# A change to a kernel

A Trainium2 kernel in raw Bass. Each change is traced through the code before it is run; then its result is given, and at the end why.

## The inputs

The reference program's inputs, by name, type and shape:

~~~text
L0_attn_x: float32 [4, 1024, 128]
L0_attn_log_A_real: float32 [128, 64]
L0_attn_A_imag: float32 [128, 64]
L0_attn_C_re: float32 [128, 64]
L0_attn_C_im: float32 [128, 64]
L0_attn_log_dt: float32 [128]
L0_attn_D: float32 [128]
L0_attn_ln_w: float32 [128]
L0_attn_ln_b: float32 [128]
L0_ffn_Wg: float32 [8, 128]
L0_ffn_W1: float32 [8, 341, 128]
L0_ffn_W2: float32 [8, 341, 128]
L0_ffn_W3: float32 [8, 128, 341]
L1_attn_W_query: float32 [128, 128]
L1_attn_W_key: float32 [128, 128]
L1_attn_W_value: float32 [128, 128]
L1_ffn_Wg: float32 [128, 8]
L1_ffn_bg: float32 [8]
L1_ffn_Wt: float32 [128, 1]
L1_ffn_bt: float32 [1]
L1_ffn_W1: float32 [8, 128, 512]
L1_ffn_b1: float32 [8, 512]
L1_ffn_W2: float32 [8, 512, 128]
L1_ffn_b2: float32 [8, 128]
~~~

## The kernel

This version passes the check below. Parts that the changes do not touch are left out, as marked.

~~~python
import math
from contextlib import ExitStack
import numpy as np
import concourse.bass as bass
from concourse import mybir
F32 = mybir.dt.float32
F32R = mybir.dt.float32r
ALU = mybir.AluOpType
ACT = mybir.ActivationFunctionType
AX = mybir.AxisListType
B, L, H = 4, 1024, 128
N = 64
P = 128
G = L // P
W = B * P
E = 8
# ... lines 17 to 22 left out
T = G * B
# ... lines 24 to 27 left out
SURE_CHUNKS = 3 + 2 * MIN_PAIRS
assert NC % 2 == 1
# ... lines 30 to 38 stand in the diff
POSITION_BANK = (0, 1, 2, 3, 4, 5, 7, 3)
BATCHES = ((0, 1), (1, 2), (2, 4), (4, 6), (6, G))
MAGIC_ROOT = 1597463007.0
RW = P + 1
SCALE = float(1.0 / np.sqrt(np.float32(H)))
LO = 32
NB = 10
HH = H // 2
CH = 16
HC = HH // 2
LEAD = G - 1
KC = HH // CH
HG = 4
C = 512
CT = C // P
M = C // P
HM = M // 2
HF = C // 2
# ... lines 57 to 60 left out
INV_2PI_HI = float(np.round(INV_2PI * 2 ** 14) / 2 ** 14)
# ... lines 62 to 64 left out
class Tally:
    def __init__(self, sem):
        self.sem, self.n = sem, 0
    def mark(self, instruction):
        instruction.then_inc(self.sem, 1)
# ... lines 70 to 76 stand in the diff
            return ctx.enter_context(nc.sbuf_tensor(name, shape, dt))
        def sem(name):
            return ctx.enter_context(nc.semaphore(name))
# ... lines 80 to 89 left out
        acc = sb("acc", [P, G, W])
# ... lines 91 to 96 left out
        ident = sb("ident", [P, P])
# ... lines 98 to 106 left out
        def tmp(name, shape, dt=F32):
            return phase.enter_context(nc.sbuf_tensor(name, shape, dt))
# ... lines 109 to 112 left out
        consts = tmp("consts", [P, LO + NB + E + E * E])
        count_up = consts[:, 0:LO]
        base_lags = consts[:, LO:LO + NB]
        rev = consts[:, LO + NB:LO + NB + E]
        upto = consts[:, LO + NB + E:].rearrange("p (e f) -> p e f", e=E)
        wg0_sb = tmp("wg0_sb", [P, E])
        wg0_centred = tmp("wg0_centred", [P, E])
        small = tmp("small", [P, 4, HH])
        ks = tmp("ks", [P, 24, HH])
        exp2 = tmp("exp2", [P, 2 * HH], mybir.dt.int32)
        th_hi = tmp("th_hi", [P, HH], F32R)
# ... lines 124 to 132 left out
        base = tmp("base", [P, 7, NB, HH])
        low = tmp("low", [P, 2, HH, LO])
        high = tmp("high", [P, 2, HH, LO])
        half_way = tmp("half_way", [P, 8, HC, LO // 2])
# ... lines 137 to 142 left out
        counts = ranks_sb[:, PREFIX:].rearrange("p (a t) -> p a t", a=2)
        before = tmp("before", [P, P])
# ... lines 145 to 150 stand in the diff
        w_lo = tmp("w_lo", [P, WCOLS], F32R)
        weights_region, phase = phase, ExitStack()
# ... lines 153 to 163 left out
        z = tmp("z", [P, M, 2, 2, W])
# ... lines 165 to 169 left out
        khat = tmp("khat", [P, M, 4, P])
        khat_region = phase
        k_out = prod.rearrange("p a (i w) -> p (a i) w", w=P)
        blank = prod[:, 4]
# ... lines 174 to 180 stand in the diff
        phase = ExitStack()
        xt1_hi = tmp("xt1_hi", [P, G, W], F32R)
# ... lines 183 to 213 left out
        attended_t = acc[:, G - 1, 0:2 * P]
        rows_y = u0_both.rearrange("p (s k b h) -> p s k b h", s=2, k=2, b=B)
        xn1_slot = lambda g: g ^ 6
        rows3 = lambda g: xn[:, g * B:(g + 1) * B, 0:P]
        for_batch = lambda a: a.rearrange("p (b h) -> p b h", b=B)
        def group(a, g):
            c, t = divmod(g, CT)
# ... lines 221 to 224 left out
        ps = ctx.enter_context(nc.psum_tensor("ps", [P, 8, W], F32))
# ... lines 226 to 240 left out
        ranked = sem("ranked")
        slots_done = sem("slots_done")
# ... lines 243 to 246 left out
        ident_done = sem("ident_done")
# ... lines 248 to 264 left out
        k_copied = sem("k_copied")
        place_done = sem("place_done")
        w0_hi_done = sem("w0_hi_done")
        w0_lo_done = sem("w0_lo_done")
# ... lines 269 to 272 left out
        w_up_in = [[sem(f"w_up_in{i}_{j}") for j in range(J0)] for i in range(2)]
# ... lines 274 to 295 left out
        k_t_done = sem("k_t_done")
        k_t_copied = sem("k_t_copied")
        khat_mm = sem("khat_mm")
        khat_copied = sem("khat_copied")
        khat_ready = sem("khat_ready")
        fwd0_in = sem("fwd0_in")
        spectra_mm = sem("spectra_mm")
        spectra_copied = sem("spectra_copied")
# ... lines 304 to 359 left out
        block = ctx.enter_context(nc.Block())
        def all_chunks(engine, body):
# ... lines 362 to 365 left out
            engine.wait_ge(slots_done, 2)
# ... lines 367 to 375 left out
        def spectrum(n):
            return n // 8, n // 4 % 2, n // 2 % 2, n % 2
        turn_bank = lambda g: 7 if g in (1, 2, 4, 6) else 6
        is_first = lambda q: isinstance(q, int) and q == 0
# ... lines 380 to 386 stand in the diff
            pieces1.append((w1_1[e], lambda a: a, e * HID1, HID1))
            pieces1.append((w2_1[e].rearrange("(j f) d -> f j d", j=J1), lambda a: a.rearrange("p (j d) -> p j d", j=J1),
                            E * HID1 + e * HID1, HID1))
        def uv_piece(m):
            return divmod(m, 4)
# ... lines 392 to 410 left out
        @block.sync
        def _(sp):
            for g in range(G):
                sp.dma_start(rows3(g), group(x, g)).then_inc(group_in[g], 16)
            sp.dma_start(wqk_sb[:], wqk_t).then_inc(wqk_in, 16)
# ... lines 416 to 419 left out
            for a in range(0, NC, 2):
                b_ = min(a + 2, NC)
# ... lines 422 to 427 stand in the diff
                if e >= 2:
                    sp.wait_ge(w0_lo_done, e - 1)
# ... lines 430 to 435 left out
            for e in range(E):
                sp.wait_ge(w0_lo_done, e + 1)
# ... lines 438 to 440 left out
                if e == 3:
                    for i, row in enumerate((skip, ln_w)):
                        sp.dma_start(vec_rows[:, i], row.partition_broadcast(P)).then_inc(rows_in, 16)
                    sp.dma_start(bias1[:], gate_bias.partition_broadcast(P)).then_inc(rows_in, 16)
                    sp.dma_start(b1_sb[:], b1).then_inc(rows_in, 16)
                    sp.dma_start(b2_sb[:], b2).then_inc(rows_in, 16)
# ... lines 447 to 461 left out
            sp.wait_ge(slots_done, 5)
# ... lines 463 to 467 left out
            for q in range(2):
                e = expert(q)
# ... lines 470 to 476 stand in the diff
            for j in range(2):
                sp.wait_ge(up_done, j + 1)
# ... lines 479 to 484 left out
            def chunk_loads(q, k, s, left, turn):
                if turn == TURNS - 2:
                    sp.wait_ge(products_done, PAIR + 2 * STEPS)
                    sp.dma_start(inv, dft_inv).then_inc(inv_in, 16)
# ... lines 489 to 507 left out
                if isinstance(q, int) and 2 <= q < 2 + G:
                    g = q - 2
                    sp.dma_start(for_batch(acc[:, g]), group(x, g)).then_inc(group_in[g], 16)
# ... lines 511 to 517 left out
            final_chunk, half = all_chunks(sp, chunk_loads)
# ... lines 519 to 521 left out
            sp.wait_ge(y_stored[1], half * 16)
            sp.sem_inc(y_all, 1)
            sp.wait_ge(y_stored[0], half * 16 + 16)
# ... lines 525 to 548 left out
            for k in range(B * G // 2):
                b, t = divmod(2 * k, G)
                c, r = divmod(t // 2, 2)
# ... lines 552 to 555 left out
        @block.gpsimd
        def _(pool):
            nc.gpsimd.memset(ones[:], 1.0).then_inc(ones_done, 1)
            nc.gpsimd.memset(ident[:], 0.0).then_inc(pool_step, 1)
            nc.gpsimd.memset(before[:], 1.0).then_inc(pool_step, 1)
            pool.wait_ge(pool_step, 2)
            nc.gpsimd.affine_select(out=ident[:], in_=ident[:], compare_op=ALU.not_equal, fill=1.0, base=0,
                                    pattern=[[-1, P]], channel_multiplier=1).then_inc(ident_done, 1)
            nc.gpsimd.affine_select(out=before[:], in_=before[:], compare_op=ALU.is_gt, fill=0.0, base=0,
                                    pattern=[[1, P]], channel_multiplier=-1).then_inc(ident_done, 1)
# ... lines 566 to 574 left out
            pool.wait_ge(slots_done, 1)
# ... lines 576 to 602 left out
        @block.scalar
        def _(act_e):
            copy = lambda dst, src: nc.scalar.activation(dst, src, ACT.Copy)
            act_e.dma_start(wg0_sb[:], wg0).then_inc(wg0_in, 16)
            for half in range(2):
                act_e.dma_start(ks[half * N:(half + 1) * N, 0, :],
                                log_dt[half * HH:(half + 1) * HH].partition_broadcast(N)).then_inc(small_in, 16)
            act_e.dma_start(small[:], state_params).then_inc(small_in, 16)
            def root0(half):
                t = slice(half * T // 2, (half + 1) * T // 2)
                act_e.wait_ge(stats_done, half + 1)
# ... lines 614 to 619 left out
                last.then_inc(xn_ready, 1)
            def xt_copy(g):
# ... lines 622 to 630 stand in the diff
                    act_e.wait_ge(w0_stored[e % 2], 16 * (e // 2))
# ... lines 632 to 638 stand in the diff
                act_e.wait_ge(flat_done, g + 1)
                copy(flat[:, g % 2], ps[0:E, 2 + g % 2]).then_inc(flat_copied, 1)
# ... lines 641 to 651 left out
            copy(counts, ps[:, 6, 0:2 * P].rearrange("p (a t) -> p a t", a=2)).then_inc(counts_copied, 1)
# ... lines 653 to 657 left out
            for e in range(2):
                w0_high(e)
# ... lines 660 to 663 left out
            copy(ws_hi[:], ps[:, 4, 0:P]).then_inc(ws_hi_done, 1)
            act_e.wait_ge(ws_in, 32)
            copy(wg1_parts[:, 0], wsmall[:]).then_inc(ws_hi_done, 1)
            for n in range(4):
                spectrum_copy(n)
# ... lines 669 to 672 left out
            for n in range(4, 6):
                spectrum_copy(n)
            for e in range(2, 4):
                w0_high(e)
            act_e.wait_ge(phase_done, 2)
            nc.scalar.activation(base[:, 4], base[:, 0], ACT.Sin, scale=TWO_PI).then_inc(base_done, 1)
# ... lines 679 to 701 stand in the diff
            def gate_half(q, s, j):
                f, r = width0(j), (s + j) % 2
                act_e.wait_ge(up_done, q * J0 + j + 1)
                nc.scalar.activation(act[0:f, r], ps[0:f, r], ACT.Silu).then_inc(act_done, 1)
            def output(q, k, s):
# ... lines 707 to 709 left out
                copy(yo[:, s].rearrange("p t h -> p (t h)"), ps[:, 4 + s]).then_inc(y_copied, 1)
# ... lines 711 to 720 left out
                    weights_high(turn - 1)
            def weights_high(n):
# ... lines 723 to 733 stand in the diff
            gate_half(0, 0, 1)
            input_high(1, 1)
            final_chunk, half = all_chunks(act_e, chunk_act)
            output(final_chunk, half, 0)
            def root(first, end, signal, stats_ready, n):
                t = slice(first * B, end * B)
                act_e.wait_ge(stats_ready, n)
                nc.scalar.activation(mid1[:, 0, t], mid1_mv[:, t, 1], ACT.Sqrt, bias=eps[:, 0:1]).then_inc(signal, 1)
            def normalised(dst, src, g, ready, n, signal):
                act_e.wait_ge(ready, n)
                for b in range(B):
                    t = slice(g * B + b, g * B + b + 1)
                    last = nc.scalar.activation(dst[:, b], src[:, b], ACT.Identity, bias=mid1[:, 2, t], scale=mid1[:, 0, t])
                last.then_inc(signal, 1)
            def pair_normalised(i):
                for g in (2 * i, 2 * i + 1):
                    normalised(rows3(g), for_batch(ps[:, POSITION_BANK[g]]), g, norm1_ready, i + 1, norm1_done)
            def gate_tanh(batch):
                t = slice(BATCHES[batch][0] * B, BATCHES[batch][1] * B)
                act_e.wait_ge(gate_soft, batch + 1)
                nc.scalar.activation(gl[:, t, 0:E + 1], gl[:, t, 0:E + 1], ACT.Tanh, scale=0.5).then_inc(gate_tanh_done, 1)
            for i in range(G // 2):
                if i == 2:
                    act_e.wait_ge(norm1_done, 1)
                    root(0, 1, root2_done, mid_stats2, 1)
                    normalised(for_batch(xn1[:, xn1_slot(0)]), rows3(0), 0, norm2_ready, 1, xn1_done)
# ... lines 760 to 763 left out
                if i == 2:
                    act_e.wait_ge(xt1_done, 1)
                    copy(xt1_hi[:, 0], ps[:, 6]).then_inc(xt1_hi_done, 1)
# ... lines 767 to 771 left out
            def u_high(m):
                b, i = uv_piece(m)
                act_e.wait_ge(uv_mm, 2 * b + i + 1)
                copy(u_dst(m, u_hi), ps[:, 7]).then_inc(uv_hi_done, 1)
            def v_high(m):
                copy(v_dst(m, v_hi), v_src(m)).then_inc(uv_hi_done, 1)
# ... lines 778 to 797 left out
            def turned_high(n):
                for a in range(2):
                    act_e.wait_ge(pt_done, 2 * n + a + 1)
                    copy(turned_dst(pt_hi, n, a), turned_src(a)).then_inc(pt_hi_done, 1)
# ... lines 802 to 805 left out
            def attended(k):
                act_e.wait_ge(pv_done, k + 1)
                copy(attended_t, ps[:, 6, 0:2 * P]).then_inc(pv_copied, 1)
# ... lines 809 to 822 left out
        @block.vector
        def _(dve):
# ... lines 825 to 853 left out
            def scale0(half):
                t = slice(half * T // 2, (half + 1) * T // 2)
                dve.wait_ge(root_done, half + 1)
# ... lines 857 to 859 left out
            X, NN, R, PP = pair(1), pair(5), pair(7), pair(9)
# ... lines 861 to 957 left out
            dve.wait_ge(ident_done, 2)
# ... lines 959 to 990 left out
            dve.wait_ge(ranked, 1)
# ... lines 992 to 1013 left out
            nc.vector.tensor_copy(slot[:], slot_f[:]).then_inc(slots_done, 1)
# ... lines 1015 to 1020 left out
            nc.vector.tensor_copy(pairs[:], R_(3)[:, 0:1]).then_inc(slots_done, 1)
            def chunk_order():
# ... lines 1023 to 1029 left out
                step.mark(nc.vector.reduce_sum(col(1), over[:, 0], AX.X))
                need(v2)
                v = step.mark(nc.vector.reduce_sum(turn, over[:, 1], AX.X))
                v2 = step.mark(nc.vector.reduce_sum(col(2), started.rearrange("p b e -> p (b e)"), AX.X))
# ... lines 1034 to 1047 left out
                step.mark(nc.vector.reduce_sum(place_of, over[:, 1], AX.X))
# ... lines 1049 to 1054 left out
            def chunk_tables():
                dve.wait_ge(order_turned, 1)
                for i, table in enumerate((chunk_at, expert_at, blocks_at)):
                    nc.vector.tensor_copy(table[0:1], ps[0:1, 6, i * NC:(i + 1) * NC]).then_inc(slots_done, 1)
            def w0_low(e):
                dve.wait_ge(w0_hi_done, e + 1)
                tt(wc[:, e % 2, :, 1], wraw[:, e % 2].rearrange("p (j w) -> p j w", j=J0), wc[:, e % 2, :, 0].bitcast(F32), sub).then_inc(w0_lo_done, 1)
# ... lines 1062 to 1070 left out
            def angles():
                k = lambda i: base[:, i]
                col = lambda a: a.unsqueeze(1).broadcast_to((P, NB, HH))
                lag = base_lags.unsqueeze(2).broadcast_to((P, NB, HH))
# ... lines 1075 to 1095 left out
            def doublings(d, levels=range(5)):
                hs = slice(d * HC, (d + 1) * HC)
                re, im, g0, g1 = low[:, 0, hs], low[:, 1, hs], high[:, 0, hs], high[:, 1, hs]
                for n in levels:
                    a, b_ = slice(0, 1 << n), slice(1 << n, 2 << n)
                    wide_ = lambda i, v: base[:, v, i, hs].unsqueeze(2).broadcast_to((P, HC, 1 << n))
                    tmp_ = lambda i: half_way[:, i, :, a]
# ... lines 1103 to 1139 left out
            discretise_rest()
            w0_low(2)
# ... lines 1142 to 1147 stand in the diff
            w0_low(6)
            w0_low(7)
# ... lines 1150 to 1156 left out
                dve.wait_ge(act_done, q * J0 + j + 1)
                tt(hid[0:f, j], act[0:f, r], ps[0:f, 2 + r], mul).then_inc(hid_done, 1)
# ... lines 1159 to 1165 stand in the diff
                        v2 = step.mark(tt(im2, im2, im, sub))
                        need(v1)
# ... lines 1168 to 1170 left out
            def product(i):
                p, j = divmod(i, PAIR)
                t, n = divmod(j, STEPS) if j < 2 * STEPS else (2, j - 2 * STEPS)
                m = p + HM * t
                Z = lambda c, ri: z[:, m, c, ri]
                K_ = lambda kind: khat[:, m, kind].unsqueeze(1).broadcast_to((P, B, P))
# ... lines 1177 to 1180 left out
                if t == 2:
                    c, a = divmod(n, 4)
                    here, there = z[:, p, c, a % 2], z[:, p + HM, c, a % 2]
# ... lines 1184 to 1188 left out
                elif n < 8:
                    ri, kind = factors[n]
                    op = tt(for_batch(T_(n)), for_batch(Z(0, ri)), K_(kind), mul)
# ... lines 1192 to 1196 left out
                elif n < 16:
                    done(10)
                    ri, kind = factors[n - 12]
                    op = tt(for_batch(T_(n - 12)), for_batch(Z(1, ri)), K_(kind), mul)
# ... lines 1201 to 1204 left out
                else:
                    done(n - 1)
                    a = 2 * (n - 18)
# ... lines 1208 to 1214 stand in the diff
                v2 = step.mark(tt(im2, im2, im, sub))
                need(v1)
# ... lines 1217 to 1219 left out
            def khat_parts():
                need(step.n)
                for m in range(M):
                    o_re, o_im = (sub, add) if m in (0, M - 1) else (add, sub)
                    v = step.mark(tt(khat[:, m, 0], khat[:, m, 0], vec_rows[:, 0], add))
                    need(v)
                    tt(khat[:, m, 2], khat[:, m, 2], khat[:, m, 1], o_re).then_inc(khat_ready, 1)
                    tt(khat[:, m, 3], khat[:, m, 3], khat[:, m, 0], o_im).then_inc(khat_ready, 1)
                dve.wait_ge(khat_ready, 2 * M)
# ... lines 1229 to 1246 left out
                    weights_low(turn - 1)
            def weights_low(n):
# ... lines 1249 to 1259 stand in the diff
            dve.wait_ge(rows_in, 80)
            v = step.mark(ts(vec_rows[:, 0], vec_rows[:, 0], 1.0, 1.0 / C, add, mul))
# ... lines 1262 to 1281 left out
            def norm_factors(first, end, root_done_, n, signal):
                t = slice(first * B, end * B)
# ... lines 1284 to 1286 left out
            def residual(g):
                dve.wait_ge(y_done, g + 1)
                moments(for_batch(ps[:, POSITION_BANK[g]]), 0, g, g, mid_stats)
            def pair_factors(i):
                norm_factors(2 * i, 2 * i + 2, root1_done, i + 1, norm1_ready)
            def last_normalised(g):
                dve.wait_ge(norm1_ready, G // 2)
                for b in range(B):
                    t = slice(g * B + b, g * B + b + 1)
# ... lines 1296 to 1310 left out
            def first_sum():
                dve.wait_ge(first_y_in, 16 * 2 * B)
                dve.wait_ge(x1_done, 1)
                for i in range(2):
                    v = add_choice(0, i, for_batch(gate_row1[:, i]))
                    need(step.mark(v))
                moments(rows3(0), 1, 0, 0, mid_stats2)
# ... lines 1318 to 1324 left out
            def scale_rows(g):
# ... lines 1326 to 1329 left out
                tt(rows3(g), rows3(g), vec_rows[:, 1].unsqueeze(1).broadcast_to((P, B, P)), mul).then_inc(scaled_done, 1)
            def layer0_sum(g):
                dve.wait_ge(scaled_done, g + 1)
                dve.wait_ge(group_in[g], 32)
                tt(rows3(g), rows3(g), for_batch(acc[:, g]), add).then_inc(x1_done, 1)
# ... lines 1335 to 1343 left out
            def unit_factors(batch, part_):
                t = slice(BATCHES[batch][0] * B, BATCHES[batch][1] * B)
                var, r, a, c = mid1_mv[:, t, 1], mid1[:, 0, t], mid1[:, 1, t], mid1[:, 2, t]
                need(step.n)
                if part_ == 0:
# ... lines 1349 to 1352 left out
                for _ in range(1 + part_):
# ... lines 1354 to 1359 left out
                if part_ == 1:
                    stt(c, mid1_mv[:, t, 0], -1.0, r, mul, mul).then_inc(norm2_ready, 1)
            def unit_normalise(g, batch):
                dve.wait_ge(norm2_ready, batch + 1)
                for b in range(B):
                    t = slice(g * B + b, g * B + b + 1)
                    last = ts(xn1[:, xn1_slot(g), b * P:(b + 1) * P], xn[:, g * B + b, 0:P], mid1[:, 0, t], mid1[:, 2, t], mul, add)
                last.then_inc(xn1_done, 1)
            def gate_logits(g):
                t = slice(g * B, (g + 1) * B)
# ... lines 1370 to 1374 left out
            def gate_parts(batch):
                t = slice(BATCHES[batch][0] * B, BATCHES[batch][1] * B)
# ... lines 1377 to 1379 left out
            def gate_shift(batch):
                gw, _, s0, _, _, s0_wide, _ = gate_parts(batch)
# ... lines 1382 to 1458 left out
            def add_final(g):
                dve.wait_ge(final_done, g + 1)
                rows_ = xn[:, bass.ds(g * B, B), 0:P]
                tt(rows_, rows_, for_batch(ps[:, 6]), add).then_inc(added_done, 1)
# ... lines 1463 to 1578 left out
            def row_max(n):
                s = n % SM
                dve.wait_ge(s_done, n + 1)
                v = step.mark(nc.vector.reduce_max(sm[:, s, 0:1], ps[:, 2 * (n % 2):2 * (n % 2) + 2].rearrange("p a w -> p (a w)"), AX.X))
                need(v)
                ts(sm[:, s, 1:2], sm[:, s, 0:1], -SCALE, None, mul).then_inc(max_done, 1)
            def hidden1(g):
                for u in range(UN1):
                    e, j = divmod(u, J1)
# ... lines 1588 to 1615 left out
            def attention_sum(k):
# ... lines 1617 to 1620 left out
                for i in range(2):
                    b, t = divmod(2 * k + i, G)
# ... lines 1623 to 1645 left out
        @block.tensor
        def _(pe):
            mm = nc.tensor.matmul
            def three(dst, a_hi, a_lo, b_hi, b_lo, first=True, last=True):
                mm(dst, a_lo, b_hi, start=first, stop=False)
                mm(dst, a_hi, b_lo, start=False, stop=False)
                return mm(dst, a_hi, b_hi, start=False, stop=last)
            pe.wait_ge(ones_done, 1)
            for _ in range(6):
                mm(ps[:, 7, 0:P], ones[:], ones[:], start=True, stop=True)
            pe.wait_ge(ident_done, 1)
            pe.wait_ge(wg0_in, 16)
            mm(ps[:, 4, P:P + E], ones[:], wg0_sb[:], start=True, stop=True).then_inc(wsum_done, 1)
            def flat_logits(g):
# ... lines 1660 to 1662 left out
                mm(ps[0:E, 2 + g % 2], wg0_centred[:], xt[:, g % 2], start=True, stop=True).then_inc(flat_done, 1)
            def logits(g):
                pe.wait_ge(flat_copied, g + 1)
                for b in range(B):
                    o = ps[:, 5, (g * B + b) * E:(g * B + b + 1) * E]
                    last = nc.tensor.transpose(o, flat[:, g % 2, b * P:(b + 1) * P], ident[0:E, 0:E])
                last.then_inc(logits_done, 1)
            for g in range(G):
                pe.wait_ge(group_in[g], 16)
                for b in range(B):
                    last = nc.tensor.transpose(ps[:, g % 2, b * P:(b + 1) * P], xn[:, g * B + b, 0:P], ident[:])
# ... lines 1674 to 1676 left out
                if g == G - 1:
                    pe.wait_ge(wqk_in, 16)
                    mm(ps[:, 4, 0:P], wqk_sb[:, 0], wqk_sb[:, 1], start=True, stop=True).then_inc(qk_mm, 1)
# ... lines 1680 to 1683 left out
            flat_logits(G - 1)
            logits(G - 2)
# ... lines 1686 to 1702 stand in the diff
            chosen = member.rearrange("p t e -> p (t e)")
            for a in range(2):
                last = mm(ps[:, 6, a * P:(a + 1) * P], chosen[:, a * P:(a + 1) * P], ones[:], start=True, stop=True)
            last.then_inc(counted, 1)
            pe.wait_ge(counts_copied, 1)
# ... lines 1708 to 1722 stand in the diff
                    heads = slice(c * CH + i * HG, c * CH + (i + 1) * HG)
                    for part_ in range(2):
                        for half in range(2):
                            states = slice(half * N, (half + 1) * N)
                            factors = (a[states, part_, heads].rearrange("p h l -> p (h l)") for a in (low, high))
                            last = mm(ps[:, k_bank(c) + half, i * P:(i + 1) * P], *factors, start=(part_ == 0), stop=(part_ == 1))
                            if part_ and i == CH // HG - 1:
                                last.then_inc(k_mm_done, 1)
            pe.wait_ge(order_done, 1)
            pe.wait_ge(k_copied, 2 * KC - 2)
# ... lines 1733 to 1759 stand in the diff
                    last = nc.tensor.transpose(ps[:, 6, t * P:(t + 1) * P], xc[:, s, t, 0:P], ident[:])
                last.then_inc(xct_done, 1)
            def up(q, s, j):
                f, r = width0(j), (s + j) % 2
                for bank, col in ((r, 0), (2 + r, P)):
                    last = three(ps[0:f, bank], wc[:, s, j, 0, col:col + f], wc[:, s, j, 1, col:col + f], xct_hi[:, s], xct_lo[:, s])
                last.then_inc(up_done, 1)
            def down(q, k, s, j):
# ... lines 1768 to 1775 left out
                for t in range(4):
                    tokens = slice(t * P, (t + 1) * P)
                    last = mm(ps[:, 4 + s, tokens], hid[0:f, j, tokens], wd[0:f, s, j * P:(j + 1) * P],
# ... lines 1779 to 1781 left out
            def chunk_products(q, k, s, left, turn):
# ... lines 1783 to 1794 left out
                    pe.wait_ge(w_up_in[1 - s][1], (k + s + 1) * 16)
                    up(q + 1, 1 - s, 1)
# ... lines 1797 to 1812 stand in the diff
            final_chunk, _ = all_chunks(pe, chunk_products)
            def logits1(g):
                pe.wait_ge(xt1_lo_done, g + 1)
                for b in range(B):
                    c = slice(b * P, (b + 1) * P)
                    o = ps[:, turn_bank(g), 2 * b * GW:2 * (b + 1) * GW]
                    mm(o, xt1_hi[:, g, c], wg1_parts[:].rearrange("p a e -> p (a e)"), start=True, stop=False)
                    last = mm(o[:, 0:GW], xt1_lo[:, g, c], wg1_parts[:, 0], start=False, stop=True)
                last.then_inc(logits1_done, 1)
            def turn1(g):
# ... lines 1823 to 1825 left out
                for b in range(B):
                    last = nc.tensor.transpose(ps[:, turn_bank(g), b * P:(b + 1) * P], xn1[:, xn1_slot(g), b * P:(b + 1) * P], ident[:])
                last.then_inc(xt1_done, 1)
            def gates_turn(batch):
# ... lines 1830 to 1834 left out
                nc.tensor.transpose(ps[0:end - first, 7, 0:P], flat[:, first:end], ident[:]).then_inc(gates1_turned, 1)
            def positions(g):
                c, t = divmod(g, CT)
# ... lines 1838 to 1841 left out
                for m in range(HM):
                    if g == 0:
                        pe.wait_ge(products_done, PAIR * (m + 1))
                    for part_ in range(2):
                        last = mm(ps[:, POSITION_BANK[g]], inv[:, m, part_, t * P:(t + 1) * P], z[:, m + HM * (t // 2), c, part_],
                                  start=(m == 0 and part_ == 0), stop=(m == HM - 1 and part_ == 1))
# ... lines 1848 to 1855 left out
            def up1(g, u):
                xh, xl = (t[:, bass.ds(g, 1), :].rearrange("p a w -> p (a w)") for t in (xt1_hi, xt1_lo))
                w = slice(u * P, (u + 1) * P)
# ... lines 1859 to 1862 left out
            def down1(g, u):
                e, j = divmod(u, J1)
                pe.wait_ge(hid1_lo_done, g * UN1 + u + 1)
                w = slice(E * HID1 + u * P, E * HID1 + (u + 1) * P)
# ... lines 1867 to 1870 left out
            def turn_out(g):
                pe.wait_ge(join1_done, (g + 1) * (E - 1))
                for b in range(B):
                    last = nc.tensor.transpose(ps[:, 6, b * P:(b + 1) * P], joined1[:, b * P:(b + 1) * P], ident[:])
# ... lines 1875 to 1923 left out
            def u_product(m):
                b, i = uv_piece(m)
                cols, gr = slice(b * P, (b + 1) * P), slice(4 * i, 4 * i + 4)
                three(ps[:, 7].rearrange("p (t j) -> p t j", t=4), ws_hi[:], ws_lo[:],
                      xt1_hi[:, gr, cols], xt1_lo[:, gr, cols]).then_inc(uv_mm, 1)
            def score_half(n, a):
                b, jt = divmod(n, G)
                cols, i = slice(b * P, (b + 1) * P), slice(a * C, (a + 1) * C)
# ... lines 1932 to 1964 left out
            def turn_probabilities(n):
                pe.wait_ge(exp1_done, n + 1)
                for a in range(2):
                    pe.wait_ge(pt_lo_done, 2 * n - 1 + a) if n else pe.wait_ge(part1_done, G * E - 1 + a)
                    for t in range(4):
                        last = nc.tensor.transpose(ps[:, 4 + a, t * P:(t + 1) * P],
                                                   prob[:, n % 2, (4 * a + t) * P:(4 * a + t + 1) * P], ident[:])
                    last.then_inc(pt_done, 1)
            def attend(k, half):
                pe.wait_ge(pt_lo_done, 4 * k + 3 + half)
                b = 2 * k // G
                pe.wait_ge(uv_lo_done, 4 * b + 3 + half)
                if half == 0:
                    pe.wait_ge(pv_copied, k) if k else pe.wait_ge(added_done, G)
                for t in range(4 * half, 4 * half + 4):
# ... lines 1980 to 1982 left out
                if half:
                    last.then_inc(pv_done, 1)
            def weigh_values(k):
# ... lines 1986 to 1990 left out
                for i in range(2):
                    last = mm(ps[:, 7, i * P:(i + 1) * P], attended_t[:, i * P:(i + 1) * P], wv_sb[:], start=True, stop=True)
# ... lines 1993 to 2011 left out
def kernel(**inputs):
# ... lines 2013 to 2015 left out
    arrays = layout({k: np.asarray(v) for k, v in inputs.items()})
    aps = {n: nc.dram_tensor(n, a.shape, F32, kind="ExternalInput").ap() for n, a in arrays.items()}
    out = nc.dram_tensor("out", (B, L, H), F32, kind="ExternalOutput").ap()
    program(nc, out=out, **aps)
# ... lines 2020 to 2026 stand in the diff
    dft = np.stack([np.cos(angle), -np.sin(angle)]).astype(np.float32)
    fwd = dft.reshape(2, CT, P, HF).transpose(2, 1, 0, 3)
    inv = dft.transpose(0, 2, 1).reshape(2, HM, P, C).transpose(2, 1, 0, 3)
    tile, expert = np.divmod(np.arange(T * E), E)
    earlier = (tile[:, None] < tile) & (expert[:, None] == expert)
    same = expert[:, None] == np.arange(E)
    prefix = np.concatenate([earlier, same] + [same & (tile[:, None] < b * T // BLOCKS) for b in range(1, BLOCKS)], 1).astype(np.float32)
# ... lines 2034 to 2040 stand in the diff
                      for n in ("W1", "W2")], 3).reshape(E, H, WA),
            np.concatenate([a["L0_ffn_W3"].transpose(0, 2, 1), np.broadcast_to(a["L0_attn_ln_b"], (E, 1, H)),
                            np.zeros((E, J0 * P - HID0 - 1, H), np.float32)], 1)
# ... lines 2044 to 2050 stand in the diff
        gate_bias=np.pad(np.concatenate([a["L1_ffn_bg"], a["L1_ffn_bt"]]), (0, GW - E - 1)),
        w1_1=a["L1_ffn_W1"],
        b1=a["L1_ffn_b1"].reshape(E * J1, P).T,
        w2_1=a["L1_ffn_W2"],
        b2=a["L1_ffn_b2"].T,
    )
    return {n: np.ascontiguousarray(v) for n, v in d.items()}
~~~

## The check

Each version is built for the chip and then run in the instruction-level simulator with its race detector on. The run must end, and the outputs must be finite and agree with the reference within bounds. A version can fail by a data race, a semaphore race, a deadlock, NaN or inf, wrong values, a read of memory that it has not written, or a refusal by the build. The simulator fills memory that was never written with NaN and refuses most reads of bytes that still belong to an earlier tile.

## Change 1, to the kernel above

~~~diff
--- before.py
+++ after.py
@@ -30,9 +30,11 @@
 GW = 10
 UN1 = E * J1
 STAGES = 3
+WARM = 4
 STEPS = 20
 PAIR = 2 * STEPS + 8
 STATIC_PAIRS = MIN_PAIRS - 2
+SPECTRA_FIRST = 13
 TURNS = 1 + 2 * STATIC_PAIRS + 4
 SM = 8
 BLOCKS = 8
@@ -70,7 +72,7 @@
         self.n += 1
         return self.n
 def program(nc, x, state_params, log_dt, skip, ln_w, wg0, w0, lag_row, prefix,
-            dft_fwd, dft_inv, wqk_t, wv, wg1, gate_bias, w1_1, b1, w2_1, b2, out):
+            dft_fwd, dft_minus, dft_inv, wqk_t, wv, wg1, gate_bias, w1_1, b1, w2_1, b2, out):
     ctx = ExitStack()
     with ctx:
         def sb(name, shape, dt=F32):
@@ -145,6 +147,7 @@
         ones = tmp("ones", [P, P])
         place = tmp("place", [P, 7 * LO])
         fwd0 = acc[:, 0:G // 2].rearrange("p t (r f) -> p t r f", r=2)
+        minus0 = acc[:, G // 2:G // 2 + 2].rearrange("p i (r f) -> p i r f", r=2)
         phase.close()
         phase = ExitStack()
         w_hi = tmp("w_hi", [P, WCOLS], F32R)
@@ -174,7 +177,7 @@
         flat = prod[0:E, 2:4]
         xt = prod[:, 6:8]
         inv = prod[:, 4:8].rearrange("p (m r) w -> p m r w", m=HM)
-        k_t = half_way[:, 0:2].rearrange("p i h l -> p (i h l)").rearrange("p (t h) -> p t h", h=P)
+        k_t = acc[:, G - 2:G].rearrange("p a w -> p (a w)").rearrange("p (t h) -> p t h", h=P)
         khat_region.close()
         spectra_region.close()
         rows_region.close()
@@ -380,7 +383,7 @@
         down_bank = lambda g, e: 6 if is_first(g) and e == 2 else 4 + e % 2
         is_at = lambda g, u, g_, u_: isinstance(g, int) and (g, u) == (g_, u_)
         k_bank = lambda c: 6 - 2 * (c % 2)
-        khat_bank = lambda n: (4, 5, 7, 1)[n]
+        khat_at = lambda d, n: (n, 2 * P) if d == 0 else ((4, 5, 7, 1)[n], 0)
         width0 = lambda j: min(P, HID0 - j * P)
         pieces1 = []
         for e in range(E):
@@ -422,6 +425,7 @@
                 sp.dma_start(slots_of[:, a:b_], blank.unsqueeze(1).broadcast_to((P, b_ - a, W))
                              ).then_inc(blanks_out, 16)
             sp.dma_start(fwd0, dft_fwd).then_inc(fwd0_in, 16)
+            sp.dma_start(minus0, dft_minus).then_inc(fwd0_in, 16)
             sp.dma_start(wv_sb[:], wv).then_inc(ws_in, 16)
             sp.dma_start(wsmall[:], wg1).then_inc(ws_in, 16)
             def w0_load(e):
@@ -470,7 +474,7 @@
                 for j in range(J0):
                     up_load(e, q, j)
                 down_load(e, q)
-            sp.wait_ge(khat_mm, M)
+            sp.wait_ge(khat_mm, 2 * M)
             sp.wait_ge(xct_done, 1)
             x_load_early(2, 0)
             e2 = expert(2)
@@ -622,9 +626,9 @@
                 act_e.wait_ge(xt_done, g + 1)
                 copy(xt[:, g % 2], ps[:, g % 2]).then_inc(xt_copied, 1)
             def spectrum_copy(n):
-                c, m, part_, odd = spectrum(n)
+                c, m, part_, other = spectrum(n)
                 act_e.wait_ge(spectra_mm, n + 1)
-                copy(z[:, m + HM * odd, c, part_], ps[:, n % 4]).then_inc(spectra_copied, 1)
+                copy(z[:, m + HM * other, c, part_], ps[:, n % 4]).then_inc(spectra_copied, 1)
             def w0_high(e):
                 act_e.wait_ge(wraw_in[e % 2], 16 * (e // 2 + 1))
                 if e >= 2:
@@ -632,7 +636,7 @@
                 copy(wc[:, e % 2, :, 0], wraw[:, e % 2].rearrange("p (j w) -> p j w", j=J0)).then_inc(w0_hi_done, 1)
             def k_copy(c):
                 for half in range(2):
-                    g = (half * KC + c) * CH // HG
+                    g = (c // 2 * 2 + half) * 2 * CH // HG + c % 2 * CH // HG
                     act_e.wait_ge(k_mm_done, 2 * c + half + 1)
                     copy(k_out[:, g:g + CH // HG], ps[:, k_bank(c) + half].rearrange("p (i w) -> p i w", w=P)).then_inc(k_copied, 1)
             def flat_copy(g):
@@ -679,23 +683,39 @@
             nc.scalar.activation(base[:, 5], base[:, 0], ACT.Sin, scale=TWO_PI / 2).then_inc(base_done, 1)
             act_e.wait_ge(base_done, 3)
             nc.scalar.activation(base[:, 5], base[:, 5], ACT.Square).then_inc(base_done, 1)
-            for n in range(6, 16):
+            for n in range(6, 11):
                 spectrum_copy(n)
-            for e in range(4, E):
-                w0_high(e)
+            w0_high(4)
+            spectrum_copy(11)
+            w0_high(5)
+            spectrum_copy(12)
             act_e.wait_ge(blanks_out, 16 * -(-NC // 2))
             act_e.wait_ge(spare_out, 16)
-            for c in range(KC):
-                k_copy(c)
-            for i in range(2):
-                act_e.wait_ge(k_t_done, i + 1)
-                copy(k_t.rearrange("p t (g a) -> p a g t", a=HG)[:, 2 * i:2 * i + 2],
-                     ps[:, 2 * i:2 * i + 2, 0:2 * P].rearrange("p a (g t) -> p a g t", t=G)).then_inc(k_t_copied, 1)
-            def khat_copy(n):
+            k_copy(0)
+            k_copy(1)
+            for n in range(SPECTRA_FIRST, 16):
+                spectrum_copy(n)
+            w0_high(6)
+            w0_high(7)
+            def k_t_copy(d):
+                groups = slice(d * G * 2, (d + 1) * G * 2)
+                act_e.wait_ge(k_t_done, HG * (d + 1))
+                copy(k_t.rearrange("p t (g a) -> p a g t", a=HG)[:, :, groups],
+                     ps[:, 0:HG, d * P:(d + 1) * P].rearrange("p a (g t) -> p a g t", t=G)).then_inc(k_t_copied, 1)
+            def khat_copy(d, n):
                 m, odd = divmod(n, 2)
-                act_e.wait_ge(khat_mm, n + 1)
-                copy(khat[:, m + HM * odd].rearrange("p (c r) h -> p r c h", c=2),
-                     ps[:, khat_bank(n)].rearrange("p (r c h) -> p r c h", r=2, c=2)).then_inc(khat_copied, 1)
+                bank, at = khat_at(d, n)
+                act_e.wait_ge(khat_mm, d * M + n + 1)
+                copy(khat[:, m + HM * odd].rearrange("p (c r) h -> p r c h", c=2)[:, :, :, d * HH:(d + 1) * HH],
+                     ps[:, bank, at:at + 2 * P].rearrange("p (r c h) -> p r c h", r=2, c=2)
+                     ).then_inc(khat_copied, 1)
+            k_t_copy(0)
+            act_e.wait_ge(w0_lo_done, E)
+            for n in range(M):
+                khat_copy(0, n)
+            k_copy(2)
+            k_copy(3)
+            k_t_copy(1)
             def input_high(q, s):
                 act_e.wait_ge(xct_done, q + 1)
                 copy(xct_hi[:, s], ps[:, 6]).then_inc(xct_hi_done, 1)
@@ -723,11 +743,9 @@
                 _, _, col, cols = pieces1[n]
                 act_e.wait_ge(wst1_in[n % STAGES], 16 * (n // STAGES + 1))
                 copy(w_hi[:, col:col + cols], wst1[:, n % STAGES, 0:cols]).then_inc(w1_hi_done, 1)
-            khat_copy(0)
             input_high(0, 0)
-            khat_copy(1)
-            khat_copy(2)
-            khat_copy(3)
+            for n in range(M):
+                khat_copy(1, n)
             act_e.wait_ge(rows_in, 80)
             nc.scalar.activation(newton[:, 0:1], eps[:, 0:1], ACT.Silu)
             gate_half(0, 0, 0)
@@ -1142,6 +1160,11 @@
             w0_low(3)
             base_powers()
             doublings(0)
+            dve.wait_ge(ident_done, 1)
+            dve.wait_ge(ranked, 1)
+            v = step.mark(nc.vector.memset(place[:], 0.0))
+            need(v)
+            nc.vector.reduce_sum(place[:, 3 * LO:4 * LO], ident.rearrange("p (a n) -> p n a", a=HG), AX.X).then_inc(place_done, 1)
             w0_low(4)
             w0_low(5)
             doublings(1, range(4))
@@ -1159,7 +1182,7 @@
             T_ = lambda i: prod[:, i]
             def spectrum_sums():
                 dve.wait_ge(spectra_copied, 16)
-                for c in range(2):
+                for c in range(1, 2):
                     for m in range(HM):
                         re, re2, im, im2 = z[:, m, c, 0], z[:, m + HM, c, 0], z[:, m, c, 1], z[:, m + HM, c, 1]
                         v1 = step.mark(tt(re2, re, re2, sub))
@@ -1208,7 +1231,7 @@
                     op = tt(Z(1, n - 18), T_(a + 4), T_(a), add)
                 op.then_inc(products_done, 1)
             def khat_sums(m):
-                dve.wait_ge(khat_copied, 2 * m + 2)
+                dve.wait_ge(khat_copied, M + 2 * m + 2)
                 parts = lambda t: khat[:, t].rearrange("p (c r) h -> p r c h", c=2)
                 (re, im), (re2, im2) = ([parts(t)[:, i] for i in range(2)] for t in (m, m + HM))
                 v1 = step.mark(tt(re2, re, re2, sub))
@@ -1249,11 +1272,6 @@
                 _, _, col, cols = pieces1[n]
                 dve.wait_ge(w1_hi_done, n + 1)
                 tt(w_lo[:, col:col + cols], wst1[:, n % STAGES, 0:cols], w_hi[:, col:col + cols].bitcast(F32), sub).then_inc(w1_lo_done, 1)
-            dve.wait_ge(ident_done, 1)
-            dve.wait_ge(ranked, 1)
-            v = step.mark(nc.vector.memset(place[:], 0.0))
-            need(v)
-            nc.vector.reduce_sum(place[:, 3 * LO:4 * LO], ident.rearrange("p (a n) -> p n a", a=HG), AX.X).then_inc(place_done, 1)
             chunk_tables()
             gates0()
             spectrum_sums()
@@ -1686,17 +1704,19 @@
             logits(G - 1)
             def spectra(numbers):
                 for n in numbers:
-                    c, m, part_, odd = spectrum(n)
+                    c, m, part_, other = spectrum(n)
                     if n >= 4:
                         pe.wait_ge(spectra_copied, n - 3)
                     elif n < 2:
                         pe.wait_ge(xt_copied, G - 1 + n)
                     if n % 8 == 0:
                         pe.wait_ge(xn_ready, 4 * (c + 1))
-                    for i in range(2):
-                        t = 2 * odd + i
-                        last = mm(for_batch(ps[:, n % 4]), fwd0[:, t, part_, m * P:(m + 1) * P], rows3(c * CT + t),
-                                  start=(i == 0), stop=(i == 1))
+                    tiles = (0, 1, 2, 3) if c == 0 else (2 * other, 2 * other + 1)
+                    for t in tiles:
+                        from_minus = c == 0 and other and t // 2 != part_
+                        table = minus0[:, t % 2] if from_minus else fwd0[:, t]
+                        last = mm(for_batch(ps[:, n % 4]), table[:, part_, m * P:(m + 1) * P], rows3(c * CT + t),
+                                  start=(t == tiles[0]), stop=(t == tiles[-1]))
                     last.then_inc(spectra_mm, 1)
             pe.wait_ge(member_done, 1)
             pe.wait_ge(ident_done, 2)
@@ -1708,15 +1728,42 @@
             for a in range(2):
                 mm(ps[:, 7, 0:T * E + BLOCKS * E], counts[:, a], prefix_sb[:, a], start=(a == 0), stop=False)
             mm(ps[:, 7, 0:T * E], before[:], chosen, start=False, stop=True).then_inc(ranked, 1)
-            pe.wait_ge(fwd0_in, 16)
-            spectra(range(16))
+            pe.wait_ge(fwd0_in, 32)
+            spectra(range(SPECTRA_FIRST))
             pe.wait_ge(ws_lo_done, 1)
+            k_halves = k_t.rearrange("p (c t) h -> p t c h", c=2)
+            def place_product(d):
+                pe.wait_ge(k_copied, 4 * d + 4)
+                pe.wait_ge(spectra_copied, 16)
+                pe.wait_ge(place_done, 1)
+                if d:
+                    pe.wait_ge(khat_copied, M)
+                for i in range(HG):
+                    for a in range(HG):
+                        block = slice(a * LO, (a + 1) * LO)
+                        last = mm(ps[:, a, d * P:(d + 1) * P], place[block, (3 - i) * LO:(7 - i) * LO],
+                                  k_out[block, d * 2 * G:(d + 1) * 2 * G, a * LO + i * G:a * LO + (i + 1) * G],
+                                  start=(i == 0), stop=(i == HG - 1))
+                        if i == HG - 1:
+                            last.then_inc(k_t_done, 1)
+            def khat_product(d, n):
+                m, odd = divmod(n, 2)
+                bank, at = khat_at(d, n)
+                if n == 0:
+                    pe.wait_ge(k_t_copied, d + 1)
+                for part_ in range(2):
+                    for i in range(2):
+                        last = mm(ps[:, bank, at + part_ * P:at + (part_ + 1) * P], fwd0[:, 2 * odd + i, part_, m * P:(m + 1) * P],
+                                  k_halves[:, 2 * odd + i, :, d * HH:(d + 1) * HH], start=(i == 0), stop=(i == 1))
+                last.then_inc(khat_mm, 1)
             for c in range(KC):
                 if c == 2:
-                    pe.wait_ge(k_copied, 4)
-                    pe.wait_ge(spectra_copied, 16)
-                    for _ in range(8):
-                        mm(ps[:, 0, 0:2 * P], ident[:], fwd0[:, 0, 0, 0:2 * P], start=True, stop=True)
+                    spectra(range(SPECTRA_FIRST, 16))
+                    place_product(0)
+                    for n in range(M):
+                        khat_product(0, n)
+                    for _ in range(WARM):
+                        mm(ps[:, 6, 0:2 * P], ident[:], fwd0[:, 0, 0, 0:2 * P], start=True, stop=True)
                 pe.wait_ge(tables_done, c // 2 + 1)
                 pe.wait_ge(k_copied, 2 * c - 2) if c >= 2 else pe.wait_ge(slots_done, 2)
                 for i in range(CH // HG):
@@ -1733,27 +1780,8 @@
             for i in range(3):
                 last = mm(ps[0:1, 6, i * NC:(i + 1) * NC], of_chunk[:, i:i + 1], order_f[:], start=True, stop=True)
             last.then_inc(order_turned, 1)
-            pe.wait_ge(place_done, 1)
-            pe.wait_ge(k_copied, 2 * KC)
-            pe.wait_ge(spectra_copied, 16)
-            for a in range(HG):
-                block = slice(a * LO, (a + 1) * LO)
-                for i in range(HG):
-                    last = mm(ps[:, a, 0:2 * P], place[block, (3 - i) * LO:(7 - i) * LO],
-                              k_out[block, :, a * LO + i * G:a * LO + (i + 1) * G],
-                              start=(i == 0), stop=(i == HG - 1))
-                if a % 2:
-                    last.then_inc(k_t_done, 1)
-            pe.wait_ge(k_t_copied, 2)
-            k_halves = k_t.rearrange("p (c t) h -> p t c h", c=2)
-            def khat_product(n):
-                m, odd = divmod(n, 2)
-                for part_ in range(2):
-                    for i in range(2):
-                        last = mm(ps[:, khat_bank(n), part_ * 2 * P:(part_ + 1) * 2 * P],
-                                  fwd0[:, 2 * odd + i, part_, m * P:(m + 1) * P],
-                                  k_halves[:, 2 * odd + i], start=(i == 0), stop=(i == 1))
-                last.then_inc(khat_mm, 1)
+            place_product(1)
+            pe.wait_ge(slots_done, 5)
             def turn_inputs(q, k, s):
                 pe.wait_ge(xc_in[s], (k + 1) * 16)
                 for t in range(4):
@@ -1797,16 +1825,13 @@
                 if left >= 2:
                     turn_inputs(q + 2, k + 1, s)
                 down(q, k, s, 2)
-            khat_product(0)
-            pe.wait_ge(slots_done, 5)
             turn_inputs(0, 0, 0)
-            khat_product(1)
-            khat_product(2)
-            khat_product(3)
+            for n in range(M):
+                khat_product(1, n)
             pe.wait_ge(xct_lo_done, 1)
             pe.wait_ge(w_up_in[0][0], 16)
             up(0, 0, 0)
-            pe.wait_ge(khat_copied, M)
+            pe.wait_ge(khat_copied, 2 * M)
             pe.wait_ge(w_up_in[0][1], 16)
             up(0, 0, 1)
             turn_inputs(1, 0, 1)
@@ -2020,7 +2045,7 @@
     return run_bass_kernel_spmd(nc, [arrays], core_ids=[0]).results[0]["out"]
 def layout(a):
     def by_state(p):
-        return p.reshape(2, HH, N).transpose(0, 2, 1).reshape(P, HH)
+        return p.reshape(2, 2, HC, N).transpose(1, 3, 0, 2).reshape(P, HH)
     freq = np.concatenate([np.arange(0, HF, 2), np.arange(1, HF, 2)]) + 0.5
     place = np.arange(C).reshape(2, P, 2).transpose(2, 0, 1).ravel()
     angle = 2 * np.pi * np.outer(place, freq) / (2 * C)
@@ -2034,7 +2059,7 @@
     d = dict(
         x=a["L0_attn_x"],
         state_params=np.stack([by_state(a["L0_attn_" + n]) for n in ("log_A_real", "A_imag", "C_re", "C_im")], 1),
-        log_dt=a["L0_attn_log_dt"], skip=a["L0_attn_D"], ln_w=a["L0_attn_ln_w"],
+        log_dt=a["L0_attn_log_dt"].reshape(2, 2, HC).transpose(1, 0, 2).ravel(), skip=a["L0_attn_D"], ln_w=a["L0_attn_ln_w"],
         wg0=a["L0_ffn_Wg"].T,
         w0=np.concatenate([
             np.stack([np.pad(a["L0_ffn_" + n].transpose(0, 2, 1), ((0, 0), (0, 0), (0, HALF0 - HID0))).reshape(E, H, J0, P)
@@ -2044,7 +2069,7 @@
             .reshape(E, J0, P, P).transpose(0, 2, 1, 3).reshape(E, P, J0 * P)], 2),
         lag_row=np.concatenate([np.arange(LO), 2 ** np.array([1, 2, 3, 4, 5, 8, 0, 9, 6, 7]), E - np.arange(E), np.tril(np.ones((E, E))).ravel()]).astype(np.float32),
         prefix=prefix.reshape(2, P, T * E + BLOCKS * E).transpose(1, 0, 2),
-        dft_fwd=fwd, dft_inv=inv,
+        dft_fwd=fwd, dft_minus=-np.stack([fwd[:, 2:4, 0], fwd[:, 0:2, 1]], 2), dft_inv=inv,
         wqk_t=np.stack([a["L1_attn_W_query"].T, a["L1_attn_W_key"].T], 1),
         wv=a["L1_attn_W_value"],
         wg1=np.pad(np.concatenate([a["L1_ffn_Wg"], a["L1_ffn_Wt"]], 1), ((0, 0), (0, GW - E - 1))),
~~~

### Trace

1. Hunks in order.
- Constants WARM=4 and SPECTRA_FIRST=13. New input `dft_minus`; `minus0` is acc[:, 4:6]. `k_t` moves from half_way[:, 0:2] to acc[:, 6:8].
- `khat_at` replaces `khat_bank`. SP adds one DMA on `fwd0_in` and waits `khat_mm` 2*M.
- ACT: `k_copy` group index, spectrum and w0 order, `k_t_copy(d)`, `khat_copy(d, n)`, and a wait on `w0_lo_done` E.
- DVE: the `place` build moves earlier, `spectrum_sums` handles only c=1, and the `khat_sums` threshold changes.
- PE: `spectra`, `place_product(d)`, `khat_product(d, n)`, the warm matmuls, and the positions of `slots_done` and `turn_inputs`.
- Host: `by_state`, `log_dt`, `dft_minus`.

2. Does the direct c=0 spectrum equal what the removed sums gave? The sums form re2 = re - re2 and im2 = im2 - im, so other=1 needs (first half - second half) for the real part and (second - first) for the imaginary part. In the new loop, part 0 uses minus for t=2,3 and part 1 uses minus for t=0,1. `-np.stack([fwd[:, 2:4, 0], fwd[:, 0:2, 1]], 2)` has shape [P,2,2,256]; index [t%2, 0] is minus tile 2+t%2 and [t%2, 1] is minus tile t%2. Both agree. other=0 sums all four tiles with fwd0. The lines completing re and im in the old sums are left out; a plain sum is the natural reading. For c=1 the tiles stay 2*other and 2*other+1, and the sums remain. `start` falls on the first tile and `stop` on the last, so each bank holds one complete group.

3. Inputs to the spectra: `pe.wait_ge(fwd0_in, 32)` covers two DMAs of 16, and the full total means that both have landed. n=0 waits `xn_ready` 4, covering row groups 0 to 3, which is what four tiles need. n=8 waits 8.

4. Head order. `by_state` gives partition half v and column u*32+c for head u*64+v*32+c. `log_dt` is reordered to [v, u, c], which matches the two DMA halves. `k_copy`: c=0 gives g=0, 8; c=1 gives 4, 12; c=2 gives 16, 24; c=3 gives 20, 28. Head/4 for chunk c, half v is (c//2)*16+v*8+(c%2)*4, the same numbers. So chunks 0 and 1 fill groups 0..15 exactly, which is the d=0 slice `d * 2 * G:(d + 1) * 2 * G`.

5. Does an earlier write into prod[:, 2] or [:, 3] hit `flat`? k_copy(0) half 1 writes group 8, that is prod[:, 2], after `k_mm_done` 2. Those PE matmuls come after the logits transposes that read flat, and PE completes matmuls in program order. `blank` is prod[:, 4], and `blanks_out` is waited before k_copy(0). This is ordered.

6. place_product(0). For i outer and a inner, each bank a receives start at i=0 and stop at i=3. The four row tiles go to four different banks, which is what the Trainium skill's PSUM page asks of different row tiles. Each call gives four increments on `k_t_done`, so the waits at 4 and 8 match. Moving operand: 32 partitions, 16 groups by 8, 128 columns, written to columns d*128..+128. `k_copied` 4 covers chunks 0 and 1; `spectra_copied` 16 frees banks 0-3.

7. k_t_copy(0): the destination is [p, 4, 16, 8] from a [p, t=8, h=128] view, and the source ps[:, 0:4, 0:128] has the same shape. Then khat_product(0, n) writes bank n columns 256..511, after `k_t_copied` 1. Does ACT read a bank that PE is writing? khat_copy(0, n) waits `khat_mm` n+1 while PE writes bank n+1, and the next user of those banks is place_product(1), which waits `khat_copied` M=4. The read and write stay apart.

8. Warm matmuls write bank 6 columns 0..255. Chunk 0 used bank 6, and its copy is within `k_copied` 4, already waited. Chunk 2 follows on PE itself. Bank 6 closes. Chunk 3 (banks 4, 5) waits `k_copied` 4, and order_turned waits 6.

9. d=1: place_product(1) waits `k_copied` 8, so banks 4 to 7 are free of k reads. Its start flag clears bits in bank a, not data, and no partial sum is open there. khat_product(1, 0) waits `k_t_copied` 2, so bank 1 is free. Banks 4, 5, 7, 1 are read by khat_copy(1, n). up(0,0,0) takes banks 0 and 2, whose k_t read is complete; up(0,0,1) takes 1 and 3 after `khat_copied` 8. turn_inputs writes bank 6 only after `slots_done` 5, after the table reads of bank 6.

10. Deadlock question. ACT runs k_copy(0), k_copy(1), spectrum 13..15, w0_high 6, 7, k_t_copy(0), the wait on `w0_lo_done` 8, khat_copy(0). PE runs spectra 0..12, k chunks 0 and 1 (needing tables_done 1 from doublings(0)), spectra 13..15 (needing copies 10..12, all issued before k_copy(0)), then place_product(0). `place_done` is signalled after doublings(0), before DVE's w0_low(4), and its waits `ident_done` and `ranked` are met earlier. w0_low(6) and (7) need w0_high(6) and (7), which need spectrum copies 13..15; those need PE's earlier progress, not tables_done 2. w0_high(6) needs the store after w0_low(4), which precedes it on DVE. No cycle.

11. The tail: PE does turn_inputs(0) then khat(1, 0..3); ACT does input_high(0, 0) then khat_copy(1). DVE waits khat_copied 6 and 8. SP waits khat_mm 8 only after the loads for chunks 0 and 1 that PE's turn needs. Every threshold is reached.

12. Storage. fwd0 is acc[:, 0:4], minus0 4:6 and k_t 6:8: disjoint. The later x loads into acc[:, g] come behind `khat_mm` 2*M, past the last read of fwd0 and k_t. k_t in half_way would clash with doublings(1); the move removes that. `khat` is now written while low and high are still read for chunks 2 and 3. Its overlaps are set by left-out allocation lines; the new `w0_lo_done` E wait suits an overlap with w0 staging. That cannot be closed on printed text.

13. khat_copy shapes: destination [p, 2, 2, 64], source 256 columns as r=2, c=2, h=64; the product writes 128 columns per part from [2, 64]. Equal. `place` stays untouched until its last PE read, as far as the printed writers show.

14. Forecast: no fault appears on the printed lines. The riskiest new access is the early khat_copy(0, n), held by `act_e.wait_ge(w0_lo_done, E)` and `khat_mm`; remaining doubt is a hidden alias, which would show as a race. A pass is expected.

Verdict before the run: it passes the check (chance of passing: 80 in 100).

### Result

The version passed the check. It also gave the right result on a Trainium2 chip.

## Why change 1 passed

A near version failed with a data race:

~~~text
PsumBankConflict: PSUM bank conflict (core 0): Activation READ(ps) and the earlier PE WRITE(ps) both use PSUM bank 4, partitions 0-31, and nothing orders them: the earlier instruction is PE instruction #264 and engine Activation is only synchronized with PE instructions through #260.
Prior Instruction I-7267 :  PE Matmult out=[dt.float32@ps_set+2432:[[4096, 128], [1, 128]]] in=[dt.float32@acc_set+3520:[[4096, 128], [512, 2], [1, 64]], dt.float32@acc_set+1792:[[4096, 128], [1, 128]]] start_tensor_calc=False stop_tensor_calc=True tile_size=(128, 128) tile_position=(0, 0)  update:S[khat_mm]++1
[cut]
~~~

From that version to this one:

~~~diff
--- before.py
+++ after.py
@@ -384,5 +384,5 @@
         is_at = lambda g, u, g_, u_: isinstance(g, int) and (g, u) == (g_, u_)
         k_bank = lambda c: 6 - 2 * (c % 2)
-        khat_at = lambda d, n: (n, 2 * P) if d == 0 else (4 + n // 2, n % 2 * 2 * P)
+        khat_at = lambda d, n: (n, 2 * P) if d == 0 else ((4, 5, 7, 1)[n], 0)
         width0 = lambda j: min(P, HID0 - j * P)
         pieces1 = []
~~~

The easiest place to break is the d=1 half of `khat`. PE issues `khat_product(1, n)` for n = 0 to 3 back to back, while ACT's `khat_copy(1, n)` waits only for `khat_mm` at `d * M + n + 1`. So ACT may read product n while PE writes product n+1, and no semaphore separates them. What keeps them apart is `((4, 5, 7, 1)[n], 0)`: every n has its own bank.

The near version's `4 + n // 2` put n=0 and n=1 both in bank 4, in different columns. Its message fits that. The output offset 2432 is 4·512 + 256 + 128, which is part 1 of n=1; the `acc` offsets give `k_t` with d=1, and `fwd0` tile 3, part 1. PE #264 is four matmuls, one product, after #260, through which ACT was synchronized. The reader is likely `khat_copy(1, 0)`, after `khat_mm` 5.

The deciding rule is in the message and the Trainium skill's PSUM page: two engines on one bank and quadrant need an order, even at disjoint columns. For d=0 the bank is n itself. Bank 1, reused for n=3, is clear because PE has waited `k_t_copied` 2 and, earlier, `khat_copied` M; `up(0, 0, 1)` returns to it after `khat_copied` 2*M.

The trace in hindsight. The pass came from sound tracing, but the decisive place was only half closed. Step 7 asked whether ACT reads a bank PE is writing and answered it for d=0. Step 9 listed "Banks 4, 5, 7, 1" and checked their earlier users and, for bank 1, the later one, without saying that PE's next product must avoid the bank ACT is reading, which is what the near version got wrong. Step 14 named the d=0 SBUF copy as riskiest instead. Step 2 supposed a plain sum in left-out lines, step 10 relied on an unprinted `tables_done` increment, and step 12 left the `khat` overlap open. The simulator result settles that no race shows there; the separate chip run gave the right result.

To carry over. When a product is split into successive PSUM groups that one engine writes while another copies out an earlier one under a per-group semaphore, check that every group the writer can reach without waiting for that copy lies in another bank or quadrant, since unordered accesses to disjoint columns of one bank and quadrant still conflict.
